# A change to a kernel

A Trainium2 kernel in raw Bass. Each change is traced through the code before it is run; then its result is given, and at the end why.

## The inputs

From the reference program:

~~~python
kernel_name = 'mk_adj_resnorm_d2_adj_512_899bd4'
~~~

The reference program's inputs, by name, type and shape:

~~~text
x: float32 [32, 512, 512]
adj: float32 [512, 512]
L0_gnn_weight: float32 [512, 512]
L0_gnn_bias: float32 [512]
L1_gnn_w_qkv: float32 [512, 1536]
L1_gnn_w_proj: float32 [512, 512]
L1_gnn_b_proj: float32 [512]
L1_gnn_ln_gamma: float32 [512]
L1_gnn_ln_beta: float32 [512]
~~~

## The kernel

This version passes the check below. Parts that the changes do not touch are left out, as marked.

~~~python
from contextlib import ExitStack
import concourse.bass as bass
from concourse import mybir
F32 = mybir.dt.float32
F32R = mybir.dt.float32r
BF16 = mybir.dt.bfloat16
ALU = mybir.AluOpType
ACT = mybir.ActivationFunctionType
P = 128
EPS = 1e-5
MASKED = -1.0e30
def graph_layers(nc, x, adj, w0, b0, wqkv, wproj, bproj, gamma, beta, out):
    B, N, D = x.shape
    T = N // P
    HEAD = 64
    PAIRS = D // (2 * HEAD)
    SCALE = float(HEAD) ** -0.5
    assert N == 512 and D == 512 and T == 4 and PAIRS == 4
    ub_dram = nc.dram_tensor("u_beta_rows", [B, N, D], F32, kind="Internal").ap()
    uth_dram = nc.dram_tensor("ut_hi", [B, T, P, T, P], F32, kind="Internal").ap()
    utl_dram = nc.dram_tensor("ut_lo", [B, T, P, T, P], F32, kind="Internal").ap()
    def rows(m):
        return m.rearrange("(t p) d -> p t d", p=P)
    def f32(ap):
        return ap.bitcast(F32)
    with ExitStack() as whole:
        def keep(name, shape, dt):
            return whole.enter_context(nc.sbuf_tensor(name, shape, dt))
# ... lines 29 to 33 left out
        ident = whole.enter_context(nc.sbuf_tensor("ident", [P, P], F32, side="right"))
        half_neg = whole.enter_context(nc.sbuf_tensor("half_neg", [P, 1], F32, side="right"))
# ... lines 36 to 38 left out
        xt_loaded = whole.enter_context(nc.semaphore("xt_loaded"))
        psum = [whole.enter_context(nc.psum_tensor(f"bank{i}", [P, 512], F32)) for i in range(8)]
        def load_u_turned(sp, b):
            for j in range(T):
                cols = slice(j * P, (j + 1) * P)
                sp.dma_start(f32(xt_hi[:, :, cols]), uth_dram[b, j]).then_inc(xt_loaded, 16)
                sp.dma_start(f32(xt_lo[:, :, cols]), utl_dram[b, j]).then_inc(xt_loaded, 16)
        with ExitStack() as first:
            def sb(name, shape, dt):
                return first.enter_context(nc.sbuf_tensor(name, shape, dt))
            def sem(name):
                return first.enter_context(nc.semaphore(name))
# ... lines 51 to 83 left out
            W_TILES = 4 * T
            def load_w(sp, g):
                sp.dma_start(w_in[:, g % T, :], w_dram[g // T][:, g % T, :]).then_inc(w_loaded[g % T], 16)
            with nc.Block() as block:
                @block.sync
                def _(sp):
                    sp.dma_start(adj_in[:], rows(adj)).then_inc(adj_loaded, 16)
                    sp.dma_start(x_in[:], rows(x[0])).then_inc(x_loaded, 16)
                    sp.dma_start(w0_in[:], rows(w0)).then_inc(w0_loaded, 16)
                    sp.dma_start(b0_row[:], b0.partition_broadcast(P)).then_inc(b0_loaded, 16)
                    for g in range(T):
                        load_w(sp, g)
                    for row, src in ((beta_row, beta), (bproj_row, bproj), (gamma_row, gamma)):
                        sp.dma_start(row[:], src.partition_broadcast(P)).then_inc(rows_loaded, 16)
                @block.gpsimd
                def _(pool):
                    pool.memset(half_neg[:], -0.5)
                    pool.memset(ident[:], 0.0).then_inc(ident_made, 1)
                    pool.wait_ge(ident_made, 1)
                    pool.affine_select(out=ident[:], in_=ident[:], compare_op=ALU.not_equal, fill=1.0, base=0,
                                       pattern=[[-1, P]], channel_multiplier=1).then_inc(ident_made, 1)
                @block.tensor
                def _(pe):
                    pe.wait_ge(ident_made, 2)
                    pe.wait_ge(adj_loaded, 16)
                    for m in range(T):
                        for n in range(T):
                            last = pe.transpose(psum[m][:, n * P:(n + 1) * P], adj_in[:, n, m * P:(m + 1) * P],
                                                ident[:])
                        last.then_inc(adj_turned, 1)
                @block.scalar
                def _(act):
                    for m in range(T):
                        act.wait_ge(adj_turned, m + 1)
                        act.activation(adjt_hi[:, m, :], psum[m][:], ACT.Copy).then_inc(adjt_hi_made, 1)
                @block.vector
                def _(dve):
                    dve.wait_ge(adj_loaded, 16)
                    dve.tensor_scalar(mask_bias[:], adj_in[:], 0.0, MASKED, ALU.is_equal, ALU.mult)
                    for m in range(T):
                        dve.wait_ge(adjt_hi_made, m + 1)
                        dve.tensor_tensor(adjt_lo[:, m, :], psum[m][:], f32(adjt_hi[:, m, :]), ALU.subtract)\
                            .then_inc(adjt_lo_made, 1)
# ... lines 127 to 151 left out
            with nc.Block() as block:
                @block.sync
                def _(sp):
                    def store_ut(b, j):
                        cols = slice(j * P, (j + 1) * P)
                        sp.wait_ge(utlo_made, b * 4 + (j + 1))
                        sp.dma_start(uth_dram[b, j], f32(ut_hi[:, :, cols])).then_inc(ut_stored[j], 16)
                        sp.dma_start(utl_dram[b, j], f32(ut_lo[:, :, cols])).then_inc(ut_stored[j], 16)
                    def store_ub(b):
                        sp.wait_ge(ub_made, b * 4 + 4)
                        sp.dma_start(rows(ub_dram[b]), ub[:]).then_inc(ub_stored, 16)
                    def load_x(b):
                        sp.wait_ge(xb_made, b * 4)
                        sp.dma_start(x_in[:], rows(x[b])).then_inc(x_loaded, 16)
                    def more_w(first):
                        for g in range(first, first + T):
                            sp.wait_ge(wlo_made, g - 3)
                            load_w(sp, g)
                    def batch(b, first=False, last=False):
                        if not last:
                            load_x(b + 1)
                        if not first:
                            store_ub(b - 1)
                            store_ut(b - 1, 2)
                            store_ut(b - 1, 3)
                        if isinstance(b, int) and b < 2:
                            more_w(4 + 8 * b)
                        if last:
                            sp.wait_ge(yz_done, b * 8 + 4)
                            for j in range(T):
                                sp.wait_ge(ut_stored[j], 32)
                            load_u_turned(sp, 0)
                        store_ut(b, 0)
                        store_ut(b, 1)
                        if isinstance(b, int) and b == 0:
                            more_w(8)
# ... lines 188 to 200 left out
                    def add_beta(b, j, first):
                        pool.wait_ge(u_made, b * 4 + (j + 1))
                        if j == 0 and not first:
                            pool.wait_ge(ub_stored, b * 16)
                        pool.tensor_tensor(ub[:, j, :], u[:, j, :], beta_row[:], ALU.add).then_inc(ub_made, 1)
                    def add_b0(b, j):
                        pool.wait_ge(xlo_made, b * 4 + (j + 1))
                        if not (isinstance(b, int) and b == 0):
                            pool.wait_ge(res_made, b * 4 + (j - 3))
                        pool.tensor_tensor(xb[:, j, :], x_in[:, j, :], b0_row[:], ALU.add).then_inc(xb_made, 1)
                    def batch(b, first=False, last=False):
                        for j in range(T):
                            pool.wait_ge(eps_added, b * 4 + (j + 1))
                            pool.tensor_tensor(rstd[:, j:j + 1], var_eps[:, j:j + 1], half_neg[:], ALU.pow)\
                                .then_inc(rstd_made, 1)
                            if not last:
                                add_b0(b + 1, j)
                        for j in range(T):
                            add_beta(b, j, first)
# ... lines 220 to 228 left out
                def _(pe):
                    def y(b, j, first=False):
# ... lines 231 to 234 left out
                        for a, c in ((x_hi, adjt_hi), (x_hi, adjt_lo), (x_lo, adjt_hi)):
                            if j == 0 and c is adjt_hi:
                                pe.wait_ge(xhi_made if a is x_hi else xlo_made, b * 4 + 4)
                            for m in range(T):
                                last = pe.matmul(bank[:], a[:, m, j * P:(j + 1) * P], c[:, m, :],
# ... lines 240 to 242 left out
                    def z(b, j):
                        bank = yz_bank[j]
                        if isinstance(b, int) and b == 0 and j == 0:
                            pe.wait_ge(w0lo_made, T)
                        for m in range(T):
                            if j == 0:
                                pe.wait_ge(ylo_made, b * 4 + (m + 1))
                            for i, (a, c) in enumerate(((yt_hi, w0_hi), (yt_hi, w0_lo), (yt_lo, w0_hi))):
                                last = pe.matmul(bank[:], a[:, m, j * P:(j + 1) * P], c[:, m, :],
                                                 start=m == 0 and i == 0, stop=m == 3 and i == 2)
                        last.then_inc(yz_done, 1)
                    def turn(b, j, free=True):
                        pe.wait_ge(u_made, b * 4 + (j + 1))
                        if free:
                            pe.wait_ge(utlo_made, b * 4 + (j - 1))
                        for d in range(T):
                            last = pe.transpose(turn_bank[j % 2][:, d * P:(d + 1) * P], u[:, j, d * P:(d + 1) * P],
                                                ident[:])
                        last.then_inc(u_turned, 1)
                    def batch(b, first=False):
                        y(b, 0, first)
                        if not first:
                            turn(b - 1, 2)
                        y(b, 1, first)
                        if not first:
                            turn(b - 1, 3)
                        y(b, 2, first)
                        y(b, 3, first)
                        z(b, 0)
                        z(b, 1)
                        z(b, 2)
                        turn(b, 0, free=not first)
                        z(b, 3)
                        turn(b, 1, free=not first)
# ... lines 277 to 282 left out
                def _(act):
                    def x_hi_part(b):
                        act.wait_ge(x_loaded, b * 16 + 16)
                        for m in range(T):
                            act.activation(x_hi[:, m, :], x_in[:, m, :], ACT.Copy).then_inc(xhi_made, 1)
                    def y_hi_part(b, j):
                        act.wait_ge(yz_done, b * 8 + (j + 1))
                        act.activation(yt_hi[:, j, :], yz_bank[j][:], ACT.Copy).then_inc(yhi_made, 1)
                    def normalise(b, j):
                        act.wait_ge(shift_made, b * 4 + (j + 1))
                        act.activation(u[:, j, :], res[:, j % 2, :], ACT.Identity, bias=shift[:, j:j + 1],
                                       scale=rstd[:, j:j + 1]).then_inc(u_made, 1)
                    def ut_hi_part(b, j):
                        act.wait_ge(u_turned, b * 4 + (j + 1))
                        if not (isinstance(b, int) and b == 0):
                            act.wait_ge(ut_stored[j], b * 32)
                        act.activation(ut_hi[:, :, j * P:(j + 1) * P],
                                       turn_bank[j % 2][:].rearrange("p (d n) -> p d n", d=T), ACT.Copy)\
                            .then_inc(uthi_made, 1)
                    def w0_hi_part():
                        act.wait_ge(w0_loaded, 16)
                        for m in range(T):
                            act.activation(w0_hi[:, m, :], w0_in[:, m, :], ACT.Copy).then_inc(w0hi_made, 1)
                    def w_hi_part(b, g):
                        if isinstance(b, int) and b < 2:
                            g += 8 * b
                            act.wait_ge(w_loaded[g % T], 16 * (g // T + 1))
                            act.activation(w_hi[:, g // T, g % T, :], w_in[:, g % T, :], ACT.Copy)\
                                .then_inc(whi_made, 1)
                    def batch(b, first=False, last=False):
                        for j in range(T):
                            y_hi_part(b, j)
                            w_hi_part(b, j)
                            if not first and j < 2:
                                ut_hi_part(b - 1, j + 2)
                        if not last:
                            x_hi_part(b + 1)
                        if not first:
                            act.wait_ge(ub_made, b * 4)
                            act.wait_ge(u_turned, b * 4)
                        normalise(b, 0)
                        w_hi_part(b, 4)
                        normalise(b, 1)
                        ut_hi_part(b, 0)
                        w_hi_part(b, 5)
                        normalise(b, 2)
                        ut_hi_part(b, 1)
                        w_hi_part(b, 6)
                        normalise(b, 3)
                        w_hi_part(b, 7)
# ... lines 333 to 342 left out
                def _(dve):
                    def x_lo_part(b, m):
                        dve.wait_ge(xhi_made, b * 4 + (m + 1))
                        dve.tensor_tensor(x_lo[:, m, :], x_in[:, m, :], f32(x_hi[:, m, :]), ALU.subtract)\
                            .then_inc(xlo_made, 1)
                    def y_lo_part(b, j):
                        dve.wait_ge(yhi_made, b * 4 + (j + 1))
                        dve.tensor_tensor(yt_lo[:, j, :], yz_bank[j][:], f32(yt_hi[:, j, :]), ALU.subtract)\
                            .then_inc(ylo_made, 1)
                    def row_stats(b, j, free=True):
# ... lines 353 to 363 left out
                        dve.wait_ge(mean_made, b * 4 + (j + 1))
                        dve.tensor_scalar(var_eps[:, j:j + 1], mean_var[:, j, 1:2], EPS, None, ALU.add)\
                            .then_inc(eps_added, 1)
                    def row_shift(b, j):
                        dve.wait_ge(rstd_made, b * 4 + (j + 1))
                        dve.tensor_scalar(shift[:, j:j + 1], mean_var[:, j, 0:1], rstd[:, j:j + 1], -1.0,
                                          ALU.mult, ALU.mult).then_inc(shift_made, 1)
                    def ut_lo_part(b, j):
                        dve.wait_ge(uthi_made, b * 4 + (j + 1))
                        cols = slice(j * P, (j + 1) * P)
                        dve.tensor_tensor(ut_lo[:, :, cols], turn_bank[j % 2][:].rearrange("p (d n) -> p d n", d=T),
                                          f32(ut_hi[:, :, cols]), ALU.subtract).then_inc(utlo_made, 1)
                    def w0_lo_part():
                        for m in range(T):
                            dve.wait_ge(w0hi_made, m + 1)
                            dve.tensor_tensor(w0_lo[:, m, :], w0_in[:, m, :], f32(w0_hi[:, m, :]), ALU.subtract)\
                                .then_inc(w0lo_made, 1)
                    def w_lo_part(b, g):
                        if isinstance(b, int) and b < 2:
                            g += 8 * b
                            dve.wait_ge(whi_made, g + 1)
                            dve.tensor_tensor(w_lo[:, g // T, g % T, :], w_in[:, g % T, :],
                                              f32(w_hi[:, g // T, g % T, :]), ALU.subtract).then_inc(wlo_made, 1)
                    def batch(b, first=False, last=False):
                        for j in range(T):
                            y_lo_part(b, j)
                            w_lo_part(b, j)
                            if not first and j < 2:
                                ut_lo_part(b - 1, j + 2)
                        if not last:
                            x_lo_part(b + 1, 0)
                            x_lo_part(b + 1, 1)
                        row_stats(b, 0, free=not first)
                        if not last:
                            x_lo_part(b + 1, 2)
                        row_shift(b, 0)
                        row_stats(b, 1, free=not first)
                        if not last:
                            x_lo_part(b + 1, 3)
                        row_shift(b, 1)
                        w_lo_part(b, 4)
                        row_stats(b, 2)
                        ut_lo_part(b, 0)
                        row_shift(b, 2)
                        w_lo_part(b, 5)
                        row_stats(b, 3)
                        ut_lo_part(b, 1)
                        row_shift(b, 3)
                        w_lo_part(b, 6)
                        w_lo_part(b, 7)
# ... lines 414 to 423 left out
        with ExitStack() as second:
            def sb(name, shape, dt):
                return second.enter_context(nc.sbuf_tensor(name, shape, dt))
            def sem(name):
                return second.enter_context(nc.semaphore(name))
            q_hi = sb("q_hi", [P, PAIRS, N], F32R)
            q_lo = sb("q_lo", [P, PAIRS, N], F32R)
            k_hi = sb("k_hi", [P, PAIRS, N], F32R)
            k_lo = sb("k_lo", [P, PAIRS, N], F32R)
            v = sb("v", [P, T, 2 * PAIRS, 2, HEAD], F32R)
            probs = sb("probs", [P, 2, 2, N], F32)
            pt_hi = sb("pt_hi", [P, 2, T, N], F32R)
            pt_lo = sb("pt_lo", [P, 2, T, N], F32R)
            ot_hi = sb("ot_hi", [P, PAIRS, N], F32R)
            ot_lo = sb("ot_lo", [P, PAIRS, N], F32R)
            ot = sb("ot", [P, N], F32)
            o = sb("o", [P, T, D], F32)
            t = sb("t", [P, D], F32)
            ub = sb("ub_row", [P, D], F32)
            bias_row = sb("bias_row", [P, 4, 2], F32)
            sums = sb("sums", [P, 4, 2], F32)
            inv_sums = sb("inv_sums", [P, 4, 2], F32)
            stats = sb("o_stats", [P, T, 2, 6], F32)
            mean_var = sb("o_mean_var", [P, T, 2, 2], F32)
            var_eps = sb("o_var_eps", [P, T, 2], F32)
            rstd = sb("o_rstd", [P, T, 2], F32)
            shift = sb("o_shift", [P, T], F32)
            s_bank, t_bank, g_bank = (psum[0:2], psum[2:4]), psum[4:6], psum[6:8]
            o_bank = g_bank
            STEPS = PAIRS * T
            STRIP = 32
            scores_made = sem("scores_made")
            max_found = sem("max_found")
            exp_made = sem("exp_made")
            inv_made = sem("inv_made")
            probs_made = sem("probs_made")
            probs_turned = sem("probs_turned")
            pthi_made = sem("pthi_made")
            ptlo_made = sem("ptlo_made")
            pv_done = sem("pv_done")
            ot_half = sem("ot_half")
            ot_summed = sem("ot_summed")
            othi_made = sem("othi_made")
            otlo_made = sem("otlo_made")
            qk_done = sem("qk_done")
            qkhi_made = sem("qkhi_made")
            qklo_made = sem("qklo_made")
            v_done = sem("v_done")
            vhi_made = sem("vhi_made")
            vlo_made = sem("vlo_made")
            proj_done = sem("proj_done")
            o_made = sem("o_made")
            stats_made = [sem(f"o_stats_made{i}") for i in range(2)]
            mean_made = [sem(f"o_mean_made{i}") for i in range(2)]
            eps_added = [sem(f"o_eps_added{i}") for i in range(2)]
            rstd_made = [sem(f"o_rstd_made{i}") for i in range(2)]
# ... lines 480 to 487 left out
            O_STEP = [4, 5, 6, 7]
            LN_STEP = [7, 9, 11, 13]
            FILL = [20, 12, 16, 0]
            BEFORE = [sum(FILL[:n]) for n in range(T)]
            assert sum(FILL) == 48
            assert LN_STEP[-1] + 2 < STEPS
            def rows_of(b, n):
                if isinstance(b, int) and b == B:
                    return probs[:, n // 2, n % 2, :], f32(xt_lo[:, n, :])
                return t[:], ub[:]
            def row_at(k, steps):
                return steps.index(k) if k in steps else None
            def output_at(b, k, j):
                if j == 1 and k == 5:
                    return None
                if k % T == j or (j == 1 and k == 7):
                    return (b - 1, PAIRS - 1) if k < T else (b, k // T - 1)
                return None
            with nc.Block() as block:
                @block.sync
                def _(sp):
                    def load_xt(b):
                        sp.wait_ge(v_done, b * 4)
                        load_u_turned(sp, b)
                    def load_ub(b, n, loaded=u_loaded):
                        sp.dma_start(rows_of(b, n)[1], ub_dram[b - 1, n * P:(n + 1) * P, :]).then_inc(loaded, 16)
                    def finish(b, last=False):
                        for n in range(T):
                            sp.wait_ge(y_made, b * 4 + (n - 3))
                            if not last and not (isinstance(b, int) and b == B - 1 and n == T - 1):
                                load_ub(b + (n + 1) // T, (n + 1) % T)
                            sp.dma_start(out[b - 1, n * P:(n + 1) * P, :], o[:, n, :]).then_inc(y_stored, 16)
# ... lines 520 to 531 left out
                def _(pool):
                    def normalise(b, k):
                        pool.wait_ge(inv_made, b * STEPS + (k + 1))
                        strip, rest = slice(0, STRIP), slice(STRIP, N)
                        pool.tensor_tensor(probs[:, k % 2, 0, strip], probs[:, k % 2, 0, strip],
                                           inv_sums[:, k % 4, 0:1].to_broadcast((P, STRIP)), ALU.mult)
                        for a, cols in ((0, rest), (1, slice(0, N))):
                            pool.tensor_scalar(probs[:, k % 2, a, cols], probs[:, k % 2, a, cols],
                                               inv_sums[:, k % 4, a:a + 1], 0.0, ALU.mult, ALU.add)\
                                .then_inc(probs_made, 1)
                    def power(b, n, i):
                        pool.wait_ge(eps_added[i], b * 4 + (n - 3))
                        pool.tensor_tensor(rstd[:, n, i:i + 1], var_eps[:, n, i:i + 1], half_neg[:], ALU.pow)\
                            .then_inc(rstd_made[i], 1)
                    def add_ub(b, n):
                        if isinstance(b, int) and b == B:
                            pool.wait_ge(last_u_loaded, 64)
                        else:
                            pool.wait_ge(u_loaded, b * 64 + 16 * (n - 3))
                        pool.wait_ge(o_added, b * 4 + (n - 3))
                        t_row, ub_row = rows_of(b, n)
                        pool.tensor_tensor(t_row, t_row, ub_row, ALU.add).then_inc(u_added, 1)
                    def batch(b, last_part=True, more=True):
                        for k in range(STEPS):
                            if last_part and row_at(k - 2, LN_STEP) is not None:
                                power(b, row_at(k - 2, LN_STEP), 1)
                            if k + 1 < STEPS or more:
                                normalise(b, k + 1)
                            if last_part and row_at(k - 1, LN_STEP) is not None:
                                add_ub(b, row_at(k - 1, LN_STEP))
                            if last_part and row_at(k, O_STEP) is not None:
                                power(b, row_at(k, O_STEP), 0)
                    normalise(0, 0)
                    batch(0, last_part=False)
                    with pool.Fori(1, B - 1, 1) as b:
                        batch(b)
                    batch(B - 1, more=False)
                    for i in range(T + 3):
                        if i < T:
                            power(B, i, 0)
                        if 0 <= i - 1 < T:
                            add_ub(B, i - 1)
                        if 0 <= i - 2 < T:
                            power(B, i - 2, 1)
                @block.tensor
                def _(pe):
                    def scores(b, k):
                        pair, n = k // T % PAIRS, k % T
                        if n == 0:
                            pe.wait_ge(qklo_made, (b + k // STEPS) * 8 + (2 * pair + 2))
                        parts = ((q_hi, k_hi), (q_hi, k_lo), (q_lo, k_hi))
                        for a in range(2):
                            if not (isinstance(b, int) and b * STEPS + k < 2):
                                pe.wait_ge(max_found, b * 32 + (2 * k + a - 3))
                        for i, (l, r) in enumerate(parts):
                            for a in range(2):
                                h = slice(a * HEAD, (a + 1) * HEAD)
                                last = pe.matmul(s_bank[k % 2][a][:], l[h, pair, n * P:(n + 1) * P], r[h, pair, :],
                                                 start=i == 0, stop=i == 2)
                                if i == 2:
                                    last.then_inc(scores_made, 1)
                    def turn(b, k):
                        for a in range(2):
                            pe.wait_ge(probs_made, b * 32 + (2 * k + a + 1))
                            if not (isinstance(b, int) and b * STEPS + k == 0):
                                pe.wait_ge(ptlo_made, b * 32 + (2 * k + a - 1))
                            for m in range(T):
                                last = pe.transpose(t_bank[a][:, m * P:(m + 1) * P],
                                                    probs[:, k % 2, a, m * P:(m + 1) * P], ident[:])
                            last.then_inc(probs_turned, 1)
                    def attend_v(b, p, last_part, more):
                        for a in range(2):
                            pe.wait_ge(pthi_made, b * 32 + (8 * p + 7 + a))
                            if p == 0:
                                if a == 0:
                                    pe.wait_ge(vlo_made, b * 4 + 4)
                            elif p == 1 and last_part:
                                pe.wait_ge(o_made, b * 4 + (a - 1))
                            elif p >= 2 and more:
                                pe.wait_ge(qklo_made, b * 8 + (4 * (p - 2) + a + 11))
                            else:
                                pe.wait_ge(ot_summed, b * 8 + (2 * p + a - 1))
                            for part in (pt_hi, pt_lo):
                                if part is pt_lo:
                                    pe.wait_ge(ptlo_made, b * 32 + (8 * p + 7 + a))
                                for m in range(T):
                                    w = v[:, m, 2 * p + a, :, :].rearrange("p s d -> p (s d)")
                                    last = pe.matmul(o_bank[a][:], w, part[:, a, m, :],
                                                     start=part is pt_hi and m == 0, stop=part is pt_lo and m == T - 1)
                            last.then_inc(pv_done, 1)
                    def qk_matmuls(b, first, count, begin=False):
                        for g in range(first, first + count):
                            i, (m, s) = g // 12, divmod(g % 12, 3)
                            if g == 0:
                                pe.wait_ge(xt_loaded, b * 128 + 128)
                            if g % 12 == 0:
                                if i % 4 >= 2 or (begin and i >= 2):
                                    pe.wait_ge(qklo_made, b * 8 + (i - 1))
                                elif not begin:
                                    pe.wait_ge(ot_summed, b * 8 + (i // 4 * 2 + i % 4 - 5))
                            pair, w = i // 2, i % 2
                            a, c = ((w_hi, xt_hi), (w_hi, xt_lo), (w_lo, xt_hi))[s]
                            last = pe.matmul(g_bank[i % 2][:], a[:, w, m, pair * P:(pair + 1) * P], c[:, m, :],
                                             start=g % 12 == 0, stop=g % 12 == 11)
                            if g % 12 == 11:
                                last.then_inc(qk_done, 1)
                    def v_matmuls(b, first, count):
                        for g in range(first, first + count):
                            n, (m, s) = g // 12, divmod(g % 12, 3)
                            if g % 12 == 0:
                                if n >= 2:
                                    pe.wait_ge(vlo_made, b * 4 + (n - 1))
                                elif isinstance(b, int) and b == 0:
                                    pe.wait_ge(qklo_made, 7 + n)
                                else:
                                    pe.wait_ge(ot_summed, b * 8 + (n - 1))
                            a, c = ((xt_hi, w_hi), (xt_hi, w_lo), (xt_lo, w_hi))[s]
                            last = pe.matmul(g_bank[n % 2][:], a[:, m, n * P:(n + 1) * P], c[:, 2, m, :],
                                             start=g % 12 == 0, stop=g % 12 == 11)
                            if g % 12 == 11:
                                last.then_inc(v_done, 1)
                    def project(b, first, count):
                        for g in range(first, first + count):
                            n, (p, s) = g // 12, divmod(g % 12, 3)
                            if g % 12 == 0:
                                if n >= 2:
                                    pe.wait_ge(o_made, b * 4 + (n - 5))
                                elif isinstance(b, int) and b == B:
                                    pe.wait_ge(ot_summed, b * 8 + (n - 1))
                                else:
                                    pe.wait_ge(ot_summed, b * 8 + (n + 1))
                            if n == 0 and s == 0 and p >= PAIRS - 2:
                                pe.wait_ge(otlo_made, b * 4 + (p - 3))
                            a, c = ((ot_hi, w_hi), (ot_hi, w_lo), (ot_lo, w_hi))[s]
                            last = pe.matmul(g_bank[n % 2][:], a[:, p, n * P:(n + 1) * P], c[:, 3, p, :],
                                             start=g % 12 == 0, stop=g % 12 == 11)
                            if g % 12 == 11:
                                last.then_inc(proj_done, 1)
                    def batch(b, last_part=True, more=True):
                        for k in range(STEPS):
                            turn(b, k)
                            if k % 2:
                                for ahead in (k + 2, k + 3):
                                    if ahead < STEPS or more:
                                        scores(b, ahead)
                            group, part = divmod(k, T)
                            if group == 0:
                                v_matmuls(b, BEFORE[part], FILL[part])
                            elif group == 1 and last_part:
                                project(b, BEFORE[part], FILL[part])
                            elif group >= 2 and more:
                                qk_matmuls(b + 1, 48 * (group - 2) + BEFORE[part], FILL[part])
                            if part == T - 1:
                                attend_v(b, group, last_part, more)
                    qk_matmuls(0, 0, 96, begin=True)
                    for k in range(3):
                        scores(0, k)
                    batch(0, last_part=False)
                    with pe.Fori(1, B - 1, 1) as b:
                        batch(b)
                    batch(B - 1, more=False)
                    project(B, 0, 48)
                @block.scalar
                def _(act):
                    def exponent(b, k):
                        for a in range(2):
                            act.wait_ge(max_found, b * 32 + (2 * k + a + 1))
                            act.activation(probs[:, k % 2, a, :], probs[:, k % 2, a, :], ACT.Exp,
                                           bias=bias_row[:, k % 4, a:a + 1], scale=-1.0,
                                           accum_out=sums[:, k % 4, a:a + 1]).then_inc(exp_made, 1)
                    def pt_hi_part(b, k):
                        n = k % T
                        for a in range(2):
                            act.wait_ge(probs_turned, b * 32 + (2 * k + a + 1))
                            act.activation(pt_hi[:, a, :, n * P:(n + 1) * P],
                                           t_bank[a][:].rearrange("p (m n) -> p m n", m=T), ACT.Copy)\
                                .then_inc(pthi_made, 1)
                    def qk_hi_part(b, i):
                        act.wait_ge(qk_done, b * 8 + (i + 1))
                        act.activation((q_hi, k_hi)[i % 2][:, i // 2, :], g_bank[i % 2][:], ACT.Copy)\
                            .then_inc(qkhi_made, 1)
                    def v_hi_part(b, n):
                        act.wait_ge(v_done, b * 4 + (n + 1))
                        act.activation(v[:, n, :, 0, :], g_bank[n % 2][:].rearrange("p (h d) -> p h d", d=HEAD),
                                       ACT.Copy).then_inc(vhi_made, 1)
                    def ot_halves(b, p):
                        act.wait_ge(pv_done, b * 8 + (2 * p + 1))
                        if not (isinstance(b, int) and b * PAIRS + p == 0):
                            act.wait_ge(otlo_made, b * 4 + p)
                        act.activation(ot[0:HEAD, :], o_bank[0][HEAD:P, :], ACT.Copy).then_inc(ot_half, 1)
                        act.wait_ge(pv_done, b * 8 + (2 * p + 2))
                        act.activation(ot[HEAD:P, :], o_bank[1][0:HEAD, :], ACT.Copy).then_inc(ot_half, 1)
                    def ot_hi_part(b, p):
                        act.wait_ge(ot_summed, b * 8 + (2 * p + 2))
                        if p == 0 and not (isinstance(b, int) and b == 0):
                            act.wait_ge(proj_done, b * 4)
                        act.activation(ot_hi[:, p, :], ot[:], ACT.Copy).then_inc(othi_made, 1)
                    def result(b, n):
                        act.wait_ge(shift_made, b * 4 + (n - 3))
                        act.activation(o[:, n, :], rows_of(b, n)[0], ACT.Identity, bias=shift[:, n:n + 1],
                                       scale=rstd[:, n, 1:2]).then_inc(y_made, 1)
                    def unit_hi(b, k, i, more):
                        if k // T == 0:
                            v_hi_part(b, i)
                        elif k // T >= 2 and more:
                            qk_hi_part(b + 1, (k // T - 2) * 4 + i)
                    def batch(b, last_part=True, more=True):
                        for k in range(STEPS):
                            if k % T == 3:
                                unit_hi(b, k, 3, more)
                            if output_at(b, k, 0) and (last_part or k >= T):
                                ot_halves(*output_at(b, k, 0))
                            pt_hi_part(b, k)
                            if last_part and row_at(k - 2, LN_STEP) is not None:
                                result(b, row_at(k - 2, LN_STEP))
                            if output_at(b, k, 1) and (last_part or k >= T):
                                ot_hi_part(*output_at(b, k, 1))
                            if k + 2 < STEPS or more:
                                exponent(b, k + 2)
                            if k % T < 3:
                                unit_hi(b, k, k % T, more)
                    for i in range(2 * PAIRS):
                        qk_hi_part(0, i)
                    exponent(0, 0)
                    exponent(0, 1)
                    batch(0, last_part=False)
                    with act.Fori(1, B - 1, 1) as b:
                        batch(b)
                    batch(B - 1, more=False)
                    ot_halves(B - 1, PAIRS - 1)
                    ot_hi_part(B - 1, PAIRS - 1)
                    for n in range(T):
                        result(B, n)
                @block.vector
                def _(dve):
                    def masked_max(b, k, waited=False):
                        if not waited:
                            dve.wait_ge(scores_made, b * 32 + (2 * k + 2))
                        for a in range(2):
                            dve.tensor_tensor_reduce(probs[:, k % 2, a, :], s_bank[k % 2][a][:], mask_bias[:, k % T, :],
                                                     -SCALE, 3.0e38, ALU.add, ALU.min,
                                                     bias_row[:, k % 4, a:a + 1]).then_inc(max_found, 1)
                    def inverse(b, k):
                        dve.wait_ge(exp_made, b * 32 + (2 * k + 2))
                        dve.reciprocal(inv_sums[:, k % 4, :], sums[:, k % 4, :]).then_inc(inv_made, 1)
                    def pt_lo_part(b, k, scores_too):
                        cols = slice(k % T * P, (k % T + 1) * P)
                        for a in range(2):
                            dve.wait_ge(pthi_made, b * 32 + (2 * k + a + 1))
                            if a == 1 and scores_too:
                                dve.wait_ge(scores_made, b * 32 + (2 * k + 6))
                            dve.tensor_tensor(pt_lo[:, a, :, cols], t_bank[a][:].rearrange("p (m n) -> p m n", m=T),
                                              f32(pt_hi[:, a, :, cols]), ALU.subtract).then_inc(ptlo_made, 1)
                    def qk_lo_part(b, i):
                        dve.wait_ge(qkhi_made, b * 8 + (i + 1))
                        hi, lo = ((q_hi, q_lo), (k_hi, k_lo))[i % 2]
                        dve.tensor_tensor(lo[:, i // 2, :], g_bank[i % 2][:], f32(hi[:, i // 2, :]), ALU.subtract)\
                            .then_inc(qklo_made, 1)
                    def v_lo_part(b, n):
                        dve.wait_ge(vhi_made, b * 4 + (n + 1))
                        dve.tensor_tensor(v[:, n, :, 1, :], g_bank[n % 2][:].rearrange("p (h d) -> p h d", d=HEAD),
                                          f32(v[:, n, :, 0, :]), ALU.subtract).then_inc(vlo_made, 1)
                    def ot_sum(b, p):
                        for a in range(2):
                            dve.wait_ge(ot_half, b * 8 + (2 * p + a + 1))
                            h = slice(a * HEAD, (a + 1) * HEAD)
                            dve.tensor_tensor(ot[h, :], o_bank[a][h, :], ot[h, :], ALU.add).then_inc(ot_summed, 1)
                    def ot_lo_part(b, p):
                        dve.wait_ge(othi_made, b * 4 + (p + 1))
                        dve.tensor_tensor(ot_lo[:, p, :], ot[:], f32(ot_hi[:, p, :]), ALU.subtract)\
                            .then_inc(otlo_made, 1)
                    def statistics(b, n, i, rows_of):
                        dve.bn_stats(stats[:, n, i, :], rows_of).then_inc(stats_made[i], 1)
                        dve.wait_ge(stats_made[i], 1)
                        dve.wait_ge(stats_made[i], b * 4 + (n - 3))
                        dve.bn_aggr(mean_var[:, n, i, :], stats[:, n, i, :]).then_inc(mean_made[i], 1)
                        dve.wait_ge(mean_made[i], b * 4 + (n - 3))
                        dve.tensor_scalar(var_eps[:, n, i:i + 1], mean_var[:, n, i, 1:2], EPS, None, ALU.add)\
                            .then_inc(eps_added[i], 1)
                    def row_shift(b, n):
                        dve.wait_ge(rstd_made[1], b * 4 + (n - 3))
                        dve.tensor_scalar(shift[:, n:n + 1], mean_var[:, n, 1, 0:1], rstd[:, n, 1:2], -1.0,
                                          ALU.mult, ALU.mult).then_inc(shift_made, 1)
                    def add_bproj(b, n):
                        dve.wait_ge(proj_done, b * 4 + (n - 3))
                        if n == 0 and not (isinstance(b, int) and b == 1):
                            dve.wait_ge(y_stored, b * 64 - 64)
                        dve.tensor_tensor(o[:, n, :], g_bank[n % 2][:], bproj_row[:], ALU.add).then_inc(o_made, 1)
                    def first_statistics(b, n):
                        dve.wait_ge(o_made, b * 4 + (n - 3))
                        statistics(b, n, 0, o[:, n, :])
                    def add_layernorm(b, n):
                        t_row = rows_of(b, n)[0]
                        if not (isinstance(b, int) and (b == B or (b == 1 and n == 0))):
                            dve.wait_ge(y_made, b * 4 + (n - 4))
                        dve.scalar_tensor_tensor(out=t_row, in0=o[:, n, :], scalar=mean_var[:, n, 0, 0:1],
                                                 in1=gamma_row[:], op0=ALU.subtract, op1=ALU.mult)\
                            .then_inc(gamma_done, 1)
                        dve.wait_ge(rstd_made[0], b * 4 + (n - 3))
                        dve.wait_ge(gamma_done, b * 4 + (n - 3))
                        dve.scalar_tensor_tensor(out=t_row, in0=t_row, scalar=rstd[:, n, 0:1], in1=o[:, n, :],
                                                 op0=ALU.mult, op1=ALU.add).then_inc(o_added, 1)
                    def last_statistics(b, n):
                        dve.wait_ge(u_added, b * 4 + (n - 3))
                        statistics(b, n, 1, rows_of(b, n)[0])
                    def unit_lo(b, k, i, more):
                        if k // T == 0:
                            v_lo_part(b, i)
                        elif k // T >= 2 and more:
                            qk_lo_part(b + 1, (k // T - 2) * 4 + i)
                    def batch(b, last_part=True, more=True):
                        for k in range(STEPS):
                            ahead = k + 2 < STEPS or more
                            if output_at(b, k, 0) and (last_part or k >= T):
                                ot_sum(*output_at(b, k, 0))
                            if k % T in (1, 2):
                                unit_lo(b, k, k % T - 1, more)
                            elif k % T == 3:
                                unit_lo(b, k, 3, more)
                            if last_part and k == O_STEP[3]:
                                add_bproj(b, 3)
                            if k + 1 < STEPS or more:
                                inverse(b, k + 1)
                            pt_lo_part(b, k, ahead)
                            if last_part and row_at(k - 2, LN_STEP) is not None:
                                row_shift(b, row_at(k - 2, LN_STEP))
                            if ahead:
                                masked_max(b, k + 2, waited=True)
                            if output_at(b, k, 1) and (last_part or k >= T):
                                ot_lo_part(*output_at(b, k, 1))
                            if last_part and row_at(k, O_STEP) is not None:
                                if k != O_STEP[3]:
                                    add_bproj(b, row_at(k, O_STEP))
                                first_statistics(b, row_at(k, O_STEP))
                            if last_part and row_at(k - 1, LN_STEP) is not None:
                                last_statistics(b, row_at(k - 1, LN_STEP))
                            if last_part and row_at(k, LN_STEP) is not None:
                                add_layernorm(b, row_at(k, LN_STEP))
                            if k % T == 2:
                                unit_lo(b, k, 2, more)
                    for i in range(2 * PAIRS):
                        qk_lo_part(0, i)
                    masked_max(0, 0)
                    masked_max(0, 1)
                    inverse(0, 0)
                    batch(0, last_part=False)
                    batch(1)
                    with dve.Fori(2, B - 1, 1) as b:
# ... lines 880 to 893 left out
_INS = ["x", "adj", "L0_gnn_weight", "L0_gnn_bias", "L1_gnn_w_qkv", "L1_gnn_w_proj", "L1_gnn_b_proj",
        "L1_gnn_ln_gamma", "L1_gnn_ln_beta"]
def kernel(**inputs):
# ... lines 897 to 902 left out
    for name in _INS:
        a = _np.ascontiguousarray(inputs[name])
        arrays[f"in_{name}_dram"] = a
        args.append(nc.dram_tensor(f"in_{name}_dram", a.shape, _mybir.dt.from_np(a.dtype), kind="ExternalInput").ap())
    shape = arrays["in_x_dram"].shape
    out = nc.dram_tensor("out_0_dram", shape, _mybir.dt.float32, kind="ExternalOutput").ap()
# ... lines 909 to 912 left out
~~~

## The check

Each version is built for the chip and then run in the instruction-level simulator with its race detector on. The run must end, and the outputs must be finite and agree with the reference within bounds. A version can fail by a data race, a semaphore race, a deadlock, NaN or inf, wrong values, a read of memory that it has not written, or a refusal by the build. The simulator fills memory that was never written with NaN and refuses most reads of bytes that still belong to an earlier tile. The race detector takes semaphore waits and drains, with what follows from them, as order. Queue order serves between TensorE's matmuls and transposes, except in the row-tile case below; on another engine it does not order a compute instruction's write after an earlier compute instruction's read, whatever the distance. It also counts as data races, when nothing orders them, two engines on one PSUM bank and 32-partition quadrant, reads included; two matmuls from different row tiles of one tiling mode into one bank and quadrant; and two Pool instructions in which different Q7 cores both read or both write the same 16 partitions, the cores being counted from each operand's start partition. A wait on an engine's compute instruction covers its earlier compute instructions. Most reads of SBUF or PSUM bytes last written under another tensor's name are refused, padding included.

## Change 1, to the kernel above

~~~diff
--- before.py
+++ after.py
@@ -452,6 +452,15 @@
             o_bank = g_bank
             STEPS = PAIRS * T
             STRIP = 32
+            def turned(k, i):
+                if k % 2:
+                    return t_bank[i][:].rearrange("p (a m n) -> p a m n", a=2, m=T)
+                return t_bank[i][:].rearrange("p (m n) -> p m n", m=T)
+            def turned_into(rows, k, i):
+                first = k % T * P
+                if k % 2:
+                    return rows[:, :, :, first + i * HEAD:first + (i + 1) * HEAD]
+                return rows[:, i, :, first:first + P]
             scores_made = sem("scores_made")
             max_found = sem("max_found")
             exp_made = sem("exp_made")
@@ -591,17 +600,31 @@
                                 if i == 2:
                                     last.then_inc(scores_made, 1)
                     def turn(b, k):
+                        if k % 2:
+                            return turn_halves(b, k)
+                        pe.wait_ge(ptlo_made, b * 32 + 2 * k) if not (isinstance(b, int) and b * STEPS + k == 0) else None
                         for a in range(2):
                             pe.wait_ge(probs_made, b * 32 + (2 * k + a + 1))
-                            if not (isinstance(b, int) and b * STEPS + k == 0):
-                                pe.wait_ge(ptlo_made, b * 32 + (2 * k + a - 1))
                             for m in range(T):
                                 last = pe.transpose(t_bank[a][:, m * P:(m + 1) * P],
                                                     probs[:, k % 2, a, m * P:(m + 1) * P], ident[:])
                             last.then_inc(probs_turned, 1)
+                    def turn_halves(b, k):
+                        for a in range(2):
+                            for m in range(T):
+                                for i in range(2):
+                                    h = slice(i * HEAD, (i + 1) * HEAD)
+                                    cols = slice((a * T + m) * HEAD, (a * T + m + 1) * HEAD)
+                                    last = pe.transpose(t_bank[i][:, cols], probs[h, k % 2, a, m * P:(m + 1) * P],
+                                                        ident[h, h])
+                        last.then_inc(probs_turned, 2)
+                    def ready_to_turn(b, k):
+                        pe.wait_ge(ptlo_made, b * 32 + 2 * k)
+                        pe.wait_ge(probs_made, b * 32 + (2 * k + 2))
                     def attend_v(b, p, last_part, more):
                         for a in range(2):
-                            pe.wait_ge(pthi_made, b * 32 + (8 * p + 7 + a))
+                            if a == 0:
+                                pe.wait_ge(pthi_made, b * 32 + (8 * p + 8))
                             if p == 0:
                                 if a == 0:
                                     pe.wait_ge(vlo_made, b * 4 + 4)
@@ -612,8 +635,8 @@
                             else:
                                 pe.wait_ge(ot_summed, b * 8 + (2 * p + a - 1))
                             for part in (pt_hi, pt_lo):
-                                if part is pt_lo:
-                                    pe.wait_ge(ptlo_made, b * 32 + (8 * p + 7 + a))
+                                if part is pt_lo and a == 0:
+                                    pe.wait_ge(ptlo_made, b * 32 + (8 * p + 8))
                                 for m in range(T):
                                     w = v[:, m, 2 * p + a, :, :].rearrange("p s d -> p (s d)")
                                     last = pe.matmul(o_bank[a][:], w, part[:, a, m, :],
@@ -669,18 +692,26 @@
                                 last.then_inc(proj_done, 1)
                     def batch(b, last_part=True, more=True):
                         for k in range(STEPS):
+                            group, part = divmod(k, T)
+                            filled = group == 0 or (last_part if group == 1 else more)
+                            if k % 2 and not filled:
+                                ready_to_turn(b, k)
                             turn(b, k)
                             if k % 2:
                                 for ahead in (k + 2, k + 3):
                                     if ahead < STEPS or more:
                                         scores(b, ahead)
-                            group, part = divmod(k, T)
-                            if group == 0:
-                                v_matmuls(b, BEFORE[part], FILL[part])
-                            elif group == 1 and last_part:
-                                project(b, BEFORE[part], FILL[part])
-                            elif group >= 2 and more:
-                                qk_matmuls(b + 1, 48 * (group - 2) + BEFORE[part], FILL[part])
+                            for first, count in ((0, FILL[part] - 1), (FILL[part] - 1, 1)):
+                                if filled and FILL[part]:
+                                    first += BEFORE[part]
+                                    if count == 1 and k % 2 == 0:
+                                        ready_to_turn(b, k + 1)
+                                    if group == 0:
+                                        v_matmuls(b, first, count)
+                                    elif group == 1:
+                                        project(b, first, count)
+                                    else:
+                                        qk_matmuls(b + 1, 48 * (group - 2) + first, count)
                             if part == T - 1:
                                 attend_v(b, group, last_part, more)
                     qk_matmuls(0, 0, 96, begin=True)
@@ -700,12 +731,9 @@
                                            bias=bias_row[:, k % 4, a:a + 1], scale=-1.0,
                                            accum_out=sums[:, k % 4, a:a + 1]).then_inc(exp_made, 1)
                     def pt_hi_part(b, k):
-                        n = k % T
-                        for a in range(2):
-                            act.wait_ge(probs_turned, b * 32 + (2 * k + a + 1))
-                            act.activation(pt_hi[:, a, :, n * P:(n + 1) * P],
-                                           t_bank[a][:].rearrange("p (m n) -> p m n", m=T), ACT.Copy)\
-                                .then_inc(pthi_made, 1)
+                        for i in range(2):
+                            act.wait_ge(probs_turned, b * 32 + (2 * k + i + 1))
+                            act.activation(turned_into(pt_hi, k, i), turned(k, i), ACT.Copy).then_inc(pthi_made, 1)
                     def qk_hi_part(b, i):
                         act.wait_ge(qk_done, b * 8 + (i + 1))
                         act.activation((q_hi, k_hi)[i % 2][:, i // 2, :], g_bank[i % 2][:], ACT.Copy)\
@@ -775,13 +803,12 @@
                         dve.wait_ge(exp_made, b * 32 + (2 * k + 2))
                         dve.reciprocal(inv_sums[:, k % 4, :], sums[:, k % 4, :]).then_inc(inv_made, 1)
                     def pt_lo_part(b, k, scores_too):
-                        cols = slice(k % T * P, (k % T + 1) * P)
                         for a in range(2):
                             dve.wait_ge(pthi_made, b * 32 + (2 * k + a + 1))
                             if a == 1 and scores_too:
                                 dve.wait_ge(scores_made, b * 32 + (2 * k + 6))
-                            dve.tensor_tensor(pt_lo[:, a, :, cols], t_bank[a][:].rearrange("p (m n) -> p m n", m=T),
-                                              f32(pt_hi[:, a, :, cols]), ALU.subtract).then_inc(ptlo_made, 1)
+                            dve.tensor_tensor(turned_into(pt_lo, k, a), turned(k, a),
+                                              f32(turned_into(pt_hi, k, a)), ALU.subtract).then_inc(ptlo_made, 1)
                     def qk_lo_part(b, i):
                         dve.wait_ge(qkhi_made, b * 8 + (i + 1))
                         hi, lo = ((q_hi, q_lo), (k_hi, k_lo))[i % 2]
~~~

### Trace

1. The diff, hunk by hunk.
   - H1 adds `turned` and `turned_into`, views of `t_bank[i]` and of `pt_hi`/`pt_lo`.
   - H2: even `turn` takes one wait, `ptlo_made` at 2k. Odd `turn` becomes `turn_halves`: 64-row transposes, row half i into `t_bank[i]`, one increment of 2 on `probs_turned`. The waits move to `ready_to_turn`. `attend_v` waits once for `pthi_made` 8p+8.
   - H3: `attend_v` waits once for `ptlo_made` 8p+8.
   - H4: the PE `batch` splits each fill into FILL-1 matmuls plus 1, with `ready_to_turn(b, k + 1)` between them at even k, or before the turn where there is no fill.
   - H5 and H6: `pt_hi_part` and `pt_lo_part` use the new views.

2. Shapes. For odd k, `cols = slice((a * T + m) * HEAD, ...)` gives starts 0, 64, ..., 448, which fill the 512 fp32 of one bank. The view "p (a m n)" with a=2, m=4 has n=64, and its target `rows[:, :, :, first + i * HEAD:...]` is [128,2,4,64]. Each transpose takes `probs[h, k % 2, a, m*128..]`, [64,128], to [128,64]: output partitions are the keys of block m and columns are the 64 rows of half i. Query column first+i*64+n is therefore right. Example k=3, i=1: columns 448..511, as the even layout would give for rows 64..127.

3. Operands. Is the identity right for i=1? `ident[h, h]` is rows and columns 64..127, a true 64x64 identity starting at partition 64 like the data. `scores` already uses 64-row operands from the same starts. The views have three free dims. The Trainium skill's DVE page on scalar operands speaks of three 3-D patterns for the tensor-tensor layout; a and m also merge, since the a step 2048 equals 4 x 512. Legal on this reading.

4. Do two row tiles meet in one bank? The inner `for i in range(2)` alternates row tiles 0 and 64, but the bank is `t_bank[i]`, so psum[4] takes only row tile 0 and psum[5] only row tile 64. The scores that follow write psum[0..3], again one row tile per bank. Full-row transposes into the same banks come only after a wait (step 6). No collision among PE writes.

5. Does one increment cover both row tiles? `last.then_inc(probs_turned, 2)` sits on i=1's final transpose. The skill's TensorE page says matmuls start and complete in program order, across row groups too, and the check says that a wait on a compute instruction covers earlier compute instructions of that engine. The count goes 2k to 2k+2; ACT's waits 2k+1 and 2k+2 both pass only afterwards. Even k still adds 1 per a, so each step totals 2 and 32 per batch. The first ACT wait for odd k cannot be met by another step's increment. The skill's summary names steps of 1 for compute semaphores, but only as what they can do on the language side; a step of 2 is a slight build risk.

6. Bank reuse. Even k waits `ptlo_made` 2k, both halves of step k-1. Odd k: `ready_to_turn(b, k+1)` at step k waits 2k+2, both subtractions of step k. DVE's read follows `pthi_made`, so ACT's reads are covered too. For b=0, k=0 the wait is skipped and nothing in this Block has used the bank. For b=1, k=0 the wait is 32, all of batch 0. Closed.

7. Is any odd turn left without its waits? Step 0: FILL 20, matmuls 0..18, `ready_to_turn(b,1)` (ptlo 2, probs 4), matmul 19, then turn 1. Step 2: FILL 16, matmuls 32..46, `ready_to_turn(b,3)`, matmul 47. k and k+1 share a group, so `filled` agrees; batch 0's group 1 and the last batch's groups 2 and 3 take `if k % 2 and not filled`. FILL[3]=0 falls on an odd part and is skipped. The matmul ranges 0..19, 20..31, 32..47 are complete.

8. Can the earlier wait deadlock? At even k PE needs pt_lo(k) and normalise(k+1) before the last fill. pt_lo(k) waits for scores k+2 (`2 * k + 6`), issued at k-1 as its k+3, or before the loop for k=0. normalise(k+1) needs inverse(k+1), which DVE issues before pt_lo(k), and exp(k+1), which ACT issues in iteration k-1. Scores k+1 were issued earlier still.

9. The withheld matmul matters at part 2: matmul 47 gives unit 3. For v and qk, ACT takes unit 3 at the start of iteration k%4==3 and DVE likewise; neither stands before pt_hi(k) or pt_lo(k) of part 2. Unit 2 ends at matmul 35, before the wait. For part 0, unit 0 ends at 11. Matmul 36 of qk wants unit 1's low part; DVE does it at iteration 10 before pt_lo(10), from ACT's iteration 9. No cycle.

10. The projection: proj_done for n=3 comes at matmul 47 of step 6, after `ready_to_turn(b,7)`. DVE's `add_bproj(b, 3)` stands in iteration 7 before inverse(8), while the wait needs inverse(7) and pt_lo(6), both in iteration 6. Pool's normalise(7) in iteration 6 stands behind `power` for n=1 at iteration 5, which needs matmul 23 of step 5. Project's 36 needs `o_made` of n=1, DVE iteration 5. Pool iteration 9's `power(...,1)` before normalise(10) rests on DVE iteration 8 and ACT/Pool work already free. No cycle.

11. Other storage. `probs` slot k%2 is overwritten by masked_max(k+2) after pt_lo(k), hence after pthi 2k+2 and probs_turned 2k+2: all reads done. `pt_hi` of group p is overwritten from step 4p+4, after probs_turned of a transpose queued behind `attend_v`. In `attend_v`, 8p+8 covers both a=0 and a=1 for pthi and ptlo; the last writers for k=4p+3 are both halves. The attend waits need only iteration 4p+3 of ACT and DVE, whose scores 4p+5 were issued just before. Closed.

12. First writes: each group's even and odd k together write all four 128-column blocks of `pt_hi` and `pt_lo` before `attend_v`. Pool's strip without increment precedes an incremented Pool instruction, so `probs_made` covers it.

13. Weighing: the riskiest new access is the odd transpose into both t_banks with no wait of its own; `pe.wait_ge(ptlo_made, b * 32 + 2 * k)` in `ready_to_turn` closes it, and separate banks per row half close the row-tile conflict. No fault was found; residual risk is a build rule on the increment of 2. The forecast is a pass.

Verdict before the run: it passes the check (chance of passing: 86 in 100).

### Result

The version passed the check.

## Why change 1 passed

A near version failed with a data race:

~~~text
PsumBankConflict: PSUM bank conflict (core 0): PE WRITE(bank5) and the earlier PE WRITE(bank5) both use PSUM bank 5, partitions 0-31, and nothing orders them: the earlier instruction is PE instruction #3750 and engine PE is only synchronized with PE instructions through #3722. PSUM collision: two Tensor Engine matmuls from different row tiles (stationary operands at SBUF partitions 64 and 0, tiling mode 64x128) write the same PSUM bank quadrant (partitions 0-127 and 0-127) without ordering. The PE array runs different row tiles of one tiling mode concurrently; on trn2 this is NRT error 1004 (PSUM_COLLISION) at 4 or more fp32 columns per matmul and silently wrong sums at 1-2 columns.
[cut]
~~~

From that version to this one (the hunks that bear on the fault; 2 others are left out):

~~~diff
--- before.py
+++ after.py
@@ -453,4 +453,13 @@
             STEPS = PAIRS * T
             STRIP = 32
+            def turned(k, i):
+                if k % 2:
+                    return t_bank[i][:].rearrange("p (a m n) -> p a m n", a=2, m=T)
+                return t_bank[i][:].rearrange("p (m n) -> p m n", m=T)
+            def turned_into(rows, k, i):
+                first = k % T * P
+                if k % 2:
+                    return rows[:, :, :, first + i * HEAD:first + (i + 1) * HEAD]
+                return rows[:, i, :, first:first + P]
             scores_made = sem("scores_made")
             max_found = sem("max_found")
@@ -602,10 +611,11 @@
                             last.then_inc(probs_turned, 1)
                     def turn_halves(b, k):
-                        for first in range(2):
+                        for a in range(2):
                             for m in range(T):
                                 for i in range(2):
-                                    a, h = (first + i) % 2, slice(i * HEAD, (i + 1) * HEAD)
-                                    last = pe.transpose(t_bank[a][:, m * P + i * HEAD:m * P + (i + 1) * HEAD],
-                                                        probs[h, k % 2, a, m * P:(m + 1) * P], ident[h, h])
+                                    h = slice(i * HEAD, (i + 1) * HEAD)
+                                    cols = slice((a * T + m) * HEAD, (a * T + m + 1) * HEAD)
+                                    last = pe.transpose(t_bank[i][:, cols], probs[h, k % 2, a, m * P:(m + 1) * P],
+                                                        ident[h, h])
                         last.then_inc(probs_turned, 2)
                     def ready_to_turn(b, k):
@@ -721,10 +732,7 @@
                                            accum_out=sums[:, k % 4, a:a + 1]).then_inc(exp_made, 1)
                     def pt_hi_part(b, k):
-                        n = k % T
-                        for a in range(2):
-                            act.wait_ge(probs_turned, b * 32 + (2 * k + a + 1))
-                            act.activation(pt_hi[:, a, :, n * P:(n + 1) * P],
-                                           t_bank[a][:].rearrange("p (m n) -> p m n", m=T), ACT.Copy)\
-                                .then_inc(pthi_made, 1)
+                        for i in range(2):
+                            act.wait_ge(probs_turned, b * 32 + (2 * k + i + 1))
+                            act.activation(turned_into(pt_hi, k, i), turned(k, i), ACT.Copy).then_inc(pthi_made, 1)
                     def qk_hi_part(b, i):
                         act.wait_ge(qk_done, b * 8 + (i + 1))
@@ -796,11 +804,10 @@
                         dve.reciprocal(inv_sums[:, k % 4, :], sums[:, k % 4, :]).then_inc(inv_made, 1)
                     def pt_lo_part(b, k, scores_too):
-                        cols = slice(k % T * P, (k % T + 1) * P)
                         for a in range(2):
                             dve.wait_ge(pthi_made, b * 32 + (2 * k + a + 1))
                             if a == 1 and scores_too:
                                 dve.wait_ge(scores_made, b * 32 + (2 * k + 6))
-                            dve.tensor_tensor(pt_lo[:, a, :, cols], t_bank[a][:].rearrange("p (m n) -> p m n", m=T),
-                                              f32(pt_hi[:, a, :, cols]), ALU.subtract).then_inc(ptlo_made, 1)
+                            dve.tensor_tensor(turned_into(pt_lo, k, a), turned(k, a),
+                                              f32(turned_into(pt_hi, k, a)), ALU.subtract).then_inc(ptlo_made, 1)
                     def qk_lo_part(b, i):
                         dve.wait_ge(qkhi_made, b * 8 + (i + 1))
~~~

The rule comes from the message, and the Trainium skill's PSUM page states it too: two matmuls from different row tiles of one tiling mode may not write one bank and quadrant without ordering.

`turn_halves` transposes 64-row halves, so `h` starts at partition 0 for i=0 and at 64 for i=1, two row tiles that the array can run at once. What keeps it right is `pe.transpose(t_bank[i][:, cols], probs[h, k % 2, a, m * P:(m + 1) * P],`: the bank follows the row half, so bank4 takes only row tile 0 and bank5 only row tile 64.

The near version chose the bank by head, `a, h = (first + i) % 2, slice(i * HEAD, (i + 1) * HEAD)`. With first=0, bank5 (a=1) got row tile 64; with first=1 it got row tile 0, and no PE wait stands between. The message names bank5 and stationary partitions 64 and 0. The pair is likely the last i=1 transpose of first=0 and an i=0 transpose of first=1.

Because each bank now holds both heads of one half, `turned` reads it as "p (a m n) -> p a m n" and `turned_into` places the half at `first + i * HEAD`, in both `pt_hi_part` and `pt_lo_part`.

The trace in hindsight. The forecast was right. Step 4 decided it: it tied psum[4] to row tile 0 and psum[5] to row tile 64, which is exactly what the near version lacked. Recounted: columns 448..511 in step 2, the `ptlo_made` value 2k+2 in step 6, matmuls 0..18 then 19 and 32..46 then 47 in step 7, and the unit ends 11, 35 and 47 in step 9 all hold. The run settles for the checker the doubts left open: the increment of 2 (step 5) and the view with three free dimensions (step 3). The skill's summary lists compute semaphores by 1, so the increment of 2 on a chip is not settled here. For the later batches, steps 8 to 10 assume the body of `with dve.Fori(2, B - 1, 1) as b:`, which is among the left-out lines.

To carry over. When a full-height transpose or matmul is split into row halves that the PE array can run at once, check that each PSUM bank and quadrant receives only one row tile between ordering waits, and that every reader's view matches the new placement.
